# A change to a kernel

A Trainium2 kernel in raw Bass. Each change is traced through the code before it is run; then its result is given, and at the end why.

## The inputs

From the reference program:

~~~python
kernel_name = 'mk_lm_tower_d1_tok_ids512_r4_9efc51'
~~~

The reference program's inputs, by name, type and shape:

~~~text
x: int32 [32, 128]
itok_BS_0_21: int32 [32, 128]
L0_tok_W_embed: float32 [22, 128]
L0_tok_W_proj: float32 [128, 128]
L0_tok_b_proj: float32 [128]
L0_tok_W_gap: float32 [256]
L0_tok_b_gap: float32 [1]
L0_attn_Wq: float32 [8, 16]
L0_attn_Wk: float32 [8, 16]
L0_attn_Wv: float32 [8, 16, 16]
L0_attn_Wm: float32 [128, 128]
L0_ffn_Wg: float32 [128, 8]
L0_ffn_W: float32 [8, 128, 512]
L0_ffn_V: float32 [8, 128, 512]
L0_ffn_W2: float32 [8, 512, 128]
~~~

## The kernel

This version passes the check below. Parts that the changes do not touch are left out, as marked.

~~~python
import concourse.bass as bass
from concourse import mybir
from contextlib import ExitStack
def tower(nc, tok_x, tok_y, we_t, w_proj, b_proj, w_gap, b_gap, iota66, wqk_pl, wv_bd, w_m, w_g, w_up, v_up, w_down,
          eye, below, head_mask, row_consts, rank8, region0, out):
    f32 = mybir.dt.float32
    i32 = mybir.dt.int32
    ALU = mybir.AluOpType
    ACT = mybir.ActivationFunctionType
    AX = mybir.AxisListType
    NB, T, E = 32, 128, 128
    NV = we_t.shape[1]
    H = T // 2
# ... lines 14 to 21 left out
    RING = 3 * ROWS
# ... lines 23 to 29 left out
    with ctx:
# ... lines 31 to 34 left out
        def sem(name):
            return ctx.enter_context(nc.semaphore(name))
# ... lines 37 to 40 left out
        NX, F = 8, 512
        FC = F // 128
        NH, HD = 8, 16
        NQ = NB // 4
        TILES = 2 * NB * T // 128 + NX - 1
        HALF = NB // 2
        EARLY = 2 * HALF * T // 128 - NX + 1
        START, UNROLLED = NB + 1, 40
        TABLE_AT, PADS_AT = HALF + 13, 30
        ROW = E + 2
        YR = 16
        MORE = 3 * NB // 4
# ... lines 53 to 59 stand in the diff
        ADD_AT = {k + 2: q for k, q in READ_AT.items()}
        STORE_AT = {HALF_READ + 7 + 2 * q: q for q in range(HALF // 4 - 1)}
        BEHIND = 14
        SCATTERS_FROM = NB + 16
        EPS = 1e-5
        xd_dram = nc.dram_tensor("xd_dram", (NX * REG + 128, ROW), f32).ap()
        y_dram = nc.dram_tensor("y_dram", (2 * NB * T, E), f32).ap()
        fr, bf16 = mybir.dt.float32r, mybir.dt.bfloat16
        V3 = 3 * NV
        wet_sb = sb("wet_sb", [E, NV])
        wproj_sb = sb("wproj_sb", [E, E])
        bproj_sb = sb("bproj_sb", [E, 1])
        wgap_sb = sb("wgap_sb", [E, 2])
        bgap_sb = sb("bgap_sb", [128, 1])
        iota_sb = sb("iota_sb", [V3, 1])
# ... lines 75 to 80 left out
        h1 = thf
# ... lines 82 to 87 left out
        mask_sb = sb("mask_sb", [128, NH])
# ... lines 89 to 94 left out
        tili = sb("tili", [128, 4, TILES + 8], i32)
# ... lines 96 to 126 left out
        raw_below = al("raw_below", [128, 128])
        tokid = al("tokid", [128, NB, 2], i32)
        bgap2 = al("bgap2", [128, 1])
        zt = al("zt", [E, NV])
        gm = al("gm", [NV, NV + 2])
        gpart = al("gpart", [NV, 3, NV], bf16)
        upart = al("upart", [NV, 3, 2], bf16)
        gleft = al("gleft", [NV, 2, NV])
        uleft = al("uleft", [NV, 2, 2])
        sums4 = al("sums4", [T, 4, NB])
        thr = al("thr", [T, NB, T])
# ... lines 138 to 144 stand in the diff
        stage = [sb(f"stage{k}", [128, F]) for k in range(2)]
        x1 = [sb(f"x1{k}", [T, 4, T]) for k in range(2)]
        xn = [sb(f"xn{k}", [T, 4, T]) for k in range(2)]
        xnt = [sb(f"xnt{k}", [128, 512]) for k in range(2)]
        rden = sb("rden", [128, T])
        heads_sb = sb("heads_sb", [128, 4, T])
        ybuf = sb("ybuf", [T, YR, T])
        ont = [sb(f"ont{k}", [128, 5 * T]) for k in range(2)]
        x3t = sb("x3t", [128, 512])
        sq = [sb(f"sq{k}", [128, 1024]) for k in range(3)]
# ... lines 155 to 158 left out
        qk_k = sb("qk_k", [128, 128])
        qs = [sb(f"qs{k}", [128, 128], fr) for k in range(2)]
        kx = [sb(f"kx{k}", [128, 1024], fr) for k in range(2)]
        va = [sb(f"va{k}", [128, 4, NH, 2 * HD]) for k in range(2)]
# ... lines 163 to 174 left out
        mn = sb("mn", [128, 3, NH])
# ... lines 176 to 185 left out
        tilesf = sb("tilesf", [128, TILES])
        tilf = sb("tilf", [128, 2, TILES])
# ... lines 188 to 197 left out
        yrow = [ybuf[:, k, :] for k in range(YR)]
# ... lines 199 to 201 left out
        dest = sb("dest", [128, YR], i32)
        rowgate = sb("rowgate", [128, YR])
        of_pt = [pt[k // 2][:, 512 * (k % 2):512 * (k % 2) + 512].rearrange("p (b j) -> p b j", j=T) for k in range(4)]
        of_h = [h0q[0][:, :, :], h0q[1][:, :, :], gb[0][:, :, :], xf[:, :, :]]
        ya = [of_pt[q % 4] for q in range(NQ)]
        yb = [of_h[q % 4] for q in range(NQ)]
# ... lines 208 to 246 left out
        s_wv = sem("s_wv")
# ... lines 248 to 268 left out
        s_qk = sem("s_qk")
        s_kx = sem("s_kx")
# ... lines 271 to 273 left out
        s_p = sem("s_p")
        s_ptp = sem("s_ptp")
        s_pta = sem("s_pta")
        s_ptd = sem("s_ptd")
        s_o = sem("s_o")
# ... lines 279 to 297 left out
        s_counts = sem("s_counts")
        s_padw = sem("s_padw")
        s_xr = [sem(f"s_xr{k}") for k in range(4)]
        s_xc = sem("s_xc")
        s_xcp = sem("s_xcp")
        s_up = sem("s_up")
        s_silu = sem("s_silu")
        s_hid = sem("s_hid")
        s_dn = sem("s_dn")
        s_y = sem("s_y")
# ... lines 308 to 313 stand in the diff
        def need(eng, s, n):
            if n > 0:
                eng.wait_ge(s, n)
        def twos(a, b):
            return bass.AP(tensor=a.tensor, offset=a.offset, ap=[a.ap[0], [b.offset - a.offset, 2], [2, H]])
        def linear(r, c):
            return XP[:, r, 2 * c + 1:2 * c + 2]
        def linear_row(r):
            return twos(linear(r, 0), linear(r, 1))
        def cells(t, s, lo, hi):
# ... lines 324 to 338 left out
        def beside(a, b):
            return bass.AP(tensor=a.tensor, offset=a.offset,
# ... lines 341 to 367 left out
        def pair(piece, n, ahead):
            if 0 <= n + ahead < NB:
                piece(n + ahead)
        def quad(piece, n, ahead):
            if (n + ahead) % 4 == 0 and 0 <= n + ahead < NB:
                piece((n + ahead) // 4)
        BACK = dict(moments=(7, 11, 15, 19, 23, 28, 36, 43), roots=(8, 12, 16, 20, 24, 28, 37, 44),
                    norms=(9, 13, 17, 22, 26, 30, 39, 46), turned=(10, 14, 18, 23, 27, 31, 40, 47),
                    inputs=(11, 15, 19, 24, 28, 32, 41, 48), logits=(13, 17, 21, 25, 29, 36, 43, 50),
                    first=(14, 18, 22, 26, 33, 37, 44, 51), second=(14, 18, 22, 26, 34, 38, 45, 52),
# ... lines 378 to 384 stand in the diff
        for group, step in ((6, 50), (7, 59)):
            SENDS.update({(step + i, 0): (group, i // 2, i % 2) for i in range(8)})
        SENT_AT = [max(n for n, half in SENDS if SENDS[n, half][0] == q) + 1 for q in range(NQ)]
        def back(piece, n, at):
            if n in BACK[at]:
                piece(BACK[at].index(n))
        def pta(n):
            return n + (n + 1) // 2
        def ptd(n):
            return n // 2
        def at_tile(k):
            return slice(k, k + 1) if isinstance(k, int) else bass.ds(k, 1)
        def round_of(k, c):
            return 16 * (k // 4 + 1) if isinstance(k, int) else (k - c) * 4 + 16
        def sent_rows(k, w):
            return 16 * (k // YR + 1) if isinstance(k, int) else k - w + 16
        def over(a, n):
            return bass.AP(tensor=a.tensor, offset=a.offset, ap=[a.ap[0], a.ap[1], [0, n]])
        def each(a, n):
            return bass.AP(tensor=a.tensor, offset=a.offset, ap=[a.ap[0], [0, n], a.ap[1]])
        def store_rows(eng, c, first, end, gauge=True, linear=True, last=False):
            for h in range(2):
# ... lines 407 to 411 left out
                for d in range(2):
                    lanes = slice(64 * h + 32 * d, 64 * h + 32 * d + 32)
                    rows = M[lanes, at:at + hi - lo, 1:H + 1] if d else N[lanes, lo % RING:lo % RING + hi - lo, :]
                    if gauge:
                        eng.dma_start(lane_rows(g_dram, d, h, lo, hi), rows).then_inc(s_glst if last else s_lst[c], 16)
# ... lines 417 to 422 left out
        def copied(i, rows):
            return 4 * i + sum(a < rows for a in PARTS[i][:-1])
# ... lines 425 to 428 left out
        def _(sp):
# ... lines 430 to 432 left out
            for k in range(2):
                half = slice(NB * T // 2 * k, NB * T // 2 * (k + 1))
                sp.dma_start(tokx[:, half], tok_x[half].partition_broadcast(V3)).then_inc(s_tokx[k], 16)
# ... lines 436 to 462 left out
            def gauge_rows(first, end):
                sp.wait_ge(s_gauge, STEPS - ROWS + end)
                store_rows(sp, BLKS - 1, first, end, linear=False, last=True)
# ... lines 466 to 491 left out
            def load_gauge(q):
# ... lines 493 to 497 left out
                b = slice(4 * q, 4 * q + 4)
                sp.dma_start(h0q[q % 2][:], g_dram[0, b].rearrange("b i j -> i b j")).then_inc(s_ldq[q % 2], 16)
                sp.dma_start(gb[q % 2][:], g_dram[1, b].rearrange("b i j -> i b j")).then_inc(s_ldq[q % 2], 16)
            def load_linear(q):
# ... lines 502 to 504 left out
                b = slice(4 * q, 4 * q + 4)
                sp.dma_start(xf[:], x_dram[0, b].rearrange("b i j -> i b j")).then_inc(s_ldx, 16)
                sp.dma_start(xb[:], x_dram[1, b].rearrange("b i j -> i b j")).then_inc(s_ldx, 16)
            def load_weights(c):
                kind, e = c // NX, c % NX
                need(sp, s_sq, c - 3)
                sp.dma_start((wup, vup)[kind][:, e, :], (w_up, v_up)[kind][e]).then_inc(s_wu, 16)
# ... lines 512 to 523 left out
            def pad(e):
                sp.wait_ge(s_counts, 1)
                row = sp.value_load(tili[0:1, 2, e:e + 1], min_val=0, max_val=NX * REG)
                sp.dma_start(xd_dram[bass.ds(row, 128), :], padt[:]).then_inc(s_padw, 16)
# ... lines 528 to 531 left out
            def load(k, c):
                row = sp.value_load(tili[0:1, 0, bass.ds(k, 1)] if not isinstance(k, int) else tili[0:1, 0, k:k + 1],
# ... lines 534 to 537 left out
                sp.dma_start(xrow[c], xd_dram[bass.ds(row, 128), :]).then_inc(s_xr[c], 16)
            rows_sent(HALF // 4, 1)
            for k in range(UNROLLED):
                if k == EARLY:
                    rows_sent(MORE // 4, 2)
                load(k, k % 4)
                if 0 <= k - PADS_AT < NX:
                    pad(k - PADS_AT)
            y = y_dram.rearrange("(k b t) e -> k t b e", k=2, t=T)
            def read_back(q):
                b = slice(4 * q, 4 * q + 4)
                if q >= NQ // 2:
                    sp.wait_ge(s_fin, 2 * (q - NQ // 2) + 2)
                sp.dma_start(ya[q], y[0][:, b, :]).then_inc(s_yl[q], 16)
# ... lines 552 to 558 stand in the diff
                    sp.wait_ge(s_ys[w], 16 * len(range(w, tiles, YR)))
            for k in range(UNROLLED, TILES):
                if k == MIDDLE:
                    rows_sent(NQ, 3)
                    sp.wait_ge(s_padw, 16 * (NX + 1))
                load(k, k % 4)
                if k in (HALF_READ, MORE_READ):
                    rows_back(HALF_DONE if k == HALF_READ else MORE_DONE)
                if k in READ_AT:
                    read_back(READ_AT[k])
                if k in STORE_AT:
                    store_out(STORE_AT[k])
# ... lines 571 to 577 stand in the diff
        @block.tensor
        def _(pe):
            pe.wait_ge(s_in, 16 * 6)
            nc.tensor.matmul(ps[:, 0, 0:NV], wproj_sb[:], wet_sb[:], start=True, stop=True).then_inc(s_small, 1)
            pe.wait_ge(s_smallv, 1)
            pe.wait_ge(s_in, 16 * 6)
            nc.tensor.matmul(ps[0:NV, 1, 0:NV], zt[:], zt[:], start=True, stop=True)
            nc.tensor.matmul(ps[0:NV, 1, NV:NV + 2], zt[:], wgap_sb[:], start=True, stop=True).then_inc(s_small, 1)
            pe.wait_ge(s_smallv, 2)
            pe.wait_ge(s_oh, 1)
            for q in range(NQ):
# ... lines 589 to 601 left out
            for b in range(NB):
                of_b = slice(b * T, b * T + T)
# ... lines 604 to 620 left out
                for k in range(4):
                    m = nc.tensor.transpose(ps[:, 0, T * k:T * k + T], xn[q % 2][:, k, :], eye_sb[:])
                m.then_inc(s_xntp, 1)
            def project(q):
                r = q % 2
                pe.wait_ge(s_xnt, q + 1)
                need(pe, s_msk, q - 4)
                for k in range(4):
                    m = nc.tensor.matmul(ps[32 * k:32 * k + 32, 2, 0:T], wqk_sb[:], xnt[r][:, T * k:T * k + T],
                                         start=True, stop=True)
                m.then_inc(s_qkp, 1)
# ... lines 632 to 638 stand in the diff
                                         start=True, stop=True)
                m.then_inc(s_d, 1)
            def turn_and_attend(n):
                turned = n - 1
                q, k = turned // 4, turned % 4
                if n < NB:
                    pe.wait_ge(s_p, n + 1)
                    need(pe, s_pta, pta(n))
                    need(pe, s_ptd, ptd(n))
                if n > 0:
                    need(pe, s_pta, pta(n))
# ... lines 650 to 655 left out
                if n < NB:
                    for h in range(NH):
                        last = nc.tensor.transpose(ps[:, 5 + h // 4, T * (h % 4):T * (h % 4) + T],
                                                   sq[n % 3][:, T * h:T * h + T], eye_sb[:])
                    last.then_inc(s_ptp, 1)
                if n > 0:
                    for h in [*range(0, NH, 2), *range(1, NH, 2)]:
# ... lines 663 to 666 left out
                    for h in [*range(0, NH, 2), *range(1, NH, 2)]:
# ... lines 668 to 670 left out
                    m.then_inc(s_o, 1)
# ... lines 672 to 677 left out
            def merge(q):
                pe.wait_ge(s_on, q + 1)
                for k in range(4):
                    c = slice(T * k, T * k + T)
# ... lines 682 to 690 left out
            def gate_logits(q):
                pe.wait_ge(s_x3t, q + 1)
                pe.wait_ge(s_qk, min(q + 5, NQ))
# ... lines 694 to 699 left out
            def ranks(q):
# ... lines 701 to 703 left out
                for j in range(4):
                    of_batch = msk[:, j, :]
                    m = nc.tensor.matmul(ps[:, 2, 320 + NX * (j + 1):320 + NX * 5], ones_sb[:],
                                         bass.AP(tensor=of_batch.tensor, offset=of_batch.offset,
                                                 ap=[of_batch.ap[0], [0, 4 - j], of_batch.ap[1]]), start=False, stop=(j == 3))
                m.then_inc(s_rkp, 1)
            def column(k, c):
                pe.wait_ge(s_xr[c], round_of(k, c))
                if not (isinstance(k, int) and k < 1):
                    pe.wait_ge(s_xc, k)
                nc.tensor.transpose(ps[:, 6, 0:T], xrow[c][:, 0:E], eye_sb[:]).then_inc(s_xcp, 1)
# ... lines 715 to 721 stand in the diff
                    for n in range(FC):
                        m = nc.tensor.matmul(ps[:, 3 + half, T * n:T * n + T], w[:, T * n:T * n + T], xcol[c % 2],
                                             start=True, stop=True)
                    m.then_inc(s_up, 1)
            def down(k, c, e):
                pe.wait_ge(s_hid, k + 1)
                if k >= 1:
                    pe.wait_ge(s_y, k)
                for n in range(FC):
                    m = nc.tensor.matmul(ps[:, 7, 0:E], hid[c % 2][:, T * n:T * n + T],
                                         wdn[:, bass.ds(e, 1), n, :].rearrange("p e n -> p (e n)"),
# ... lines 733 to 769 left out
            for k in range(UNROLLED, TILES + 1):
                if k < TILES:
                    up(k, k % 4)
                if k + 1 < TILES:
# ... lines 774 to 777 left out
        def _(act):
# ... lines 779 to 781 left out
            for dst, src in ((wqk_sb[:], wqk_pl), (raw_v[:], wv_bd), (raw_m[:], w_m),
                             (wg_sb[:], w_g), (eye_sb[:], eye), (raw_below[:], below), (mask_sb[:], head_mask),
# ... lines 784 to 807 left out
            nc.scalar.activation(bass.AP(tensor=of_ones.tensor, offset=of_ones.offset,
                                         ap=[of_ones.ap[0], of_ones.ap[1], [2, H]]),
                                 bass.AP(tensor=ones.tensor, offset=ones.offset, ap=[ones.ap[0], [0, 6], [1, H]]),
# ... lines 811 to 826 left out
            def to_right_half(i, e):
                of_m, of_x = edge_rows(e)
                if of_m is not None:
                    act.wait_ge(s_row, i * ROWS + of_m)
                    m, m_to = M[0:64, slot_of(i, of_m), H:H + 1], M[64:128, slot_of(i, of_m + SKEW), 0:1]
                if of_x is not None:
                    act.wait_ge(s_lin, i * ROWS + of_x)
                    x, x_to = linear(of_x, H)[0:64], linear(of_x + SKEW, 0)[64:128]
                if of_m is not None and of_x is not None:
                    edge(beside(m_to, x_to), beside(m, x))
                elif of_m is not None:
# ... lines 838 to 874 left out
            def root_second(q):
                if BACK['roots'][q] >= START:
# ... lines 877 to 882 left out
            def values(q):
                need(act, s_o, 4 * q - 4)
# ... lines 885 to 887 left out
                nc.scalar.activation(bass.AP(tensor=v.tensor, offset=v.offset,
                                             ap=[v.ap[0], [4 * HD, 2 * NH], [3 * HD, 2], [1, HD]]),
                                     xn[q % 2][:].rearrange("p b (c j d) -> p (b c) j d", j=2, d=HD),
                                     ACT.Copy).then_inc(s_va, 1)
            def qk_high(q):
                act.wait_ge(s_qkp, q + 1)
                need(act, s_qk, q)
                nc.scalar.activation(qk_hi[:], ps[:, 2, 0:T], ACT.Copy).then_inc(s_qkh, 1)
            def square(n):
                act.wait_ge(s_d, n + 1)
                need(act, s_ptp, n - 2)
                nc.scalar.activation(sq[n % 3][:], ps[:, 3:5, :].rearrange("p a n -> p (a n)"),
                                     ACT.Square, scale=1.0 / HD ** 0.25).then_inc(s_sq, 1)
            def exponentials(n):
                act.wait_ge(s_mn, n + 1)
                for h in range(NH):
                    v = sq[n % 3][:, T * h:T * h + T]
                    m = nc.scalar.activation(v, v, ACT.Exp, bias=mn[:, n % 3, h:h + 1], scale=-1.0)
                m.then_inc(s_p, 1)
            def turned(n):
                act.wait_ge(s_ptp, n + 1)
                need(act, s_o, n - 1)
# ... lines 910 to 912 left out
            def numerators(q):
                act.wait_ge(s_o, 4 * q + 4)
# ... lines 915 to 927 left out
            def columns(k, c):
                act.wait_ge(s_xcp, k + 1)
                if not (isinstance(k, int) and k < 2):
                    act.wait_ge(s_up, 2 * k - 2)
                nc.scalar.activation(xcol[c % 2], ps[:, 6, 0:T], ACT.Copy).then_inc(s_xc, 1)
            def silu(k, c):
                act.wait_ge(s_up, 2 * k + 1)
                if not (isinstance(k, int) and k < 2):
                    act.wait_ge(s_hid, k - 1)
                nc.scalar.activation(act_up[c % 2], ps[:, 3, :], ACT.Silu).then_inc(s_silu, 1)
            def gated(k, w):
                act.wait_ge(s_dn, k + 1)
                act.wait_ge(s_dest, k + 1)
                if not (isinstance(k, int) and k < YR):
                    act.wait_ge(s_ys[w], sent_rows(k, w) - 16)
                nc.scalar.activation(yrow[w], ps[:, 7, 0:E], ACT.Copy, scale=rowgate[:, w:w + 1]).then_inc(s_y, 1)
            def gate_weights_of(k):
                if k in (0, EARLY, MIDDLE):
# ... lines 946 to 963 stand in the diff
                    tile_begins(k, k % 4)
                pair(square, n, 2)
                front(root_first, n, 'norms')
                front(qk_high, n, 'keys')
                front(tokens_high, n, 'high')
                front(posterior, n, 'exps')
                pair(exponentials, n, 1)
                pair(turned, n, 0)
                quad(numerators, n, -4)
                back(root_second, n, 'roots')
                back(inputs, n, 'inputs')
                quad(values, n, 2)
# ... lines 976 to 993 stand in the diff
            pool.wait_ge(s_pad0, 1)
            pool.memset(padt[:, E:E + 1], float(2 * NB * T)).then_inc(s_pad0, 1)
            pool.iota(tili[:, 3, 0:TILES], [[1, TILES]], base=0, channel_multiplier=0)
            pool.memset(ones_sb[:], 1.0).then_inc(s_consts, 1)
            pool.iota(tokid[:], [[T, NB], [NB * T, 2]], base=0, channel_multiplier=1).then_inc(s_consts, 1)
            pool.memset(M[:, :, 0:1], NEG)
            pool.memset(XP[:, :, 1:2], X0)
            pool.memset(XP[:, 0, 2:PAIRS], X0)
            pool.memset(spread_sb[:], 0.0)
            pool.memset(ones_f[:], 1.0).then_inc(s_init, 1)
# ... lines 1004 to 1020 left out
            def differences(s):
# ... lines 1022 to 1024 left out
                pool.tensor_tensor(C3[:, k, :, :].rearrange("p (r d) c -> p r d c", d=2),
                                   bass.AP(tensor=m.tensor, offset=m.offset, ap=[m.ap[0], [H + 1, 2], [1, 2], [1, H]]),
                                   bass.AP(tensor=n.tensor, offset=n.offset, ap=[n.ap[0], [0, 2], [0, 2], [1, H]]),
# ... lines 1028 to 1040 left out
            pool.wait_ge(s_const, 16 * 10)
            for k in range(4):
                eye = eye_sb[:, 2 * k:2 * k + 1]
                of_heads = bass.AP(tensor=eye.tensor, offset=eye.offset, ap=[eye.ap[0], [32, 4], [1, 2], [0, HD]])
                m = pool.tensor_copy(heads_sb[:, k, :].rearrange("p (c j d) -> p c j d", j=2, d=HD), of_heads)
            m.then_inc(s_consts, 1)
            def send(n, half):
                if (n, half) not in SENDS:
                    return
                q, k, j = SENDS[n, half]
                if q < NQ // 2 - 1 and half == 0:
# ... lines 1052 to 1057 stand in the diff
                    pool.wait_ge(s_y, n - START - 1)
                pool.wait_ge(s_slot, q + 1)
                pool.wait_ge(s_x3c, q + 1)
                pool.wait_ge(s_pay, q + 1)
                pool.indirect_dma_start(xd_dram, bass.IndirectOffsetOnAxis(slot[:, q, j, k:k + 1], 0),
                                        pay[q % 3][:, k, j, :], None).then_inc(s_sc[2 * k + j], 16)
            def inputs_normed(q):
                pool.wait_ge(s_hs, q + 1)
                for k in range(4):
                    m = pool.tensor_scalar(h1[:, 4 * q + k, :], h0q[q % 2][:, k, :], hs[:, q % 2, 0, k:k + 1],
                                           hs[:, q % 2, 1, k:k + 1], ALU.mult, ALU.add)
                m.then_inc(s_hx, 1)
# ... lines 1070 to 1077 stand in the diff
            def sent(q):
                if q + 2 >= NQ:
                    return
                for k in range(8):
# ... lines 1082 to 1091 stand in the diff
            for n in STEPS_OF_ATTENTION:
                front(keys_of_heads, n, 'keys')
# ... lines 1094 to 1104 stand in the diff
                scatter(k, k % YR)
        @block.vector
        def _(dve):
            chain = [0]
            def link(ins):
                chain[0] += 1
                ins.then_inc(s_dv, 1)
                dve.wait_ge(s_dv, chain[0])
            V_ = nc.vector
            dve.wait_ge(s_small, 1)
            V_.tensor_scalar(zt[:], ps[:, 0, 0:NV], bproj_sb[:, 0:1], None, ALU.add).then_inc(s_smallv, 1)
# ... lines 1116 to 1128 left out
            for k in range(2):
                half = slice(NB * T // 2 * k, NB * T // 2 * (k + 1))
                dve.wait_ge(s_tokx[k], 16)
                V_.tensor_scalar(ohx[:, half], tokx[:, half], iota_sb[:, 0:1], None, ALU.is_equal).then_inc(s_oh, 1)
# ... lines 1133 to 1137 left out
            link(V_.tensor_scalar(bgap2[:], bgap_sb[:], -2.0, None, ALU.mult))
            dve.wait_ge(s_small, 3)
            of_tokens = ps[:, 0, 0:3 * NB]
            V_.tensor_reduce(sums4[:], bass.AP(tensor=of_tokens.tensor, offset=of_tokens.offset,
                                               ap=[of_tokens.ap[0], [0, 4], [3, NB], [1, 3]]), AX.X, ALU.add).then_inc(s_sums, 1)
            dve.wait_ge(s_small, 4)
            V_.tensor_scalar(n2a[:], ps[:, 0, T:T + 1], -2.0 / T, bgap2[:, 0:1], ALU.mult, ALU.add).then_inc(s_gap, 1)
# ... lines 1145 to 1153 left out
            for i in range(BLKS):
# ... lines 1155 to 1161 left out
                def weigh(k):
# ... lines 1163 to 1167 left out
                    nc.vector.tensor_tensor(twos(u[:, 0:1], u[:, 1:2]), linear_row(k), weights_of(i * ROWS + k)[:, 0:2, ::2],
                                            ALU.mult).then_inc(s_weigh, 1)
# ... lines 1170 to 1180 left out
                def sum_of_row(k):
# ... lines 1182 to 1187 left out
                    nc.vector.tensor_tensor_scan(XP[:, k + 1, 2:PAIRS], weights_of(s)[:, 2, :], U[:, k % 2, :], linear(k + 1, 0),
                                                 ALU.mult, ALU.add).then_inc(s_lin, 1)
# ... lines 1190 to 1198 left out
                if i < BLKS - 1:
                    def from_row(t, r):
                        a = t[:, slot_of(i, ROWS) + r, :]
                        return bass.AP(tensor=a.tensor, offset=a.offset, ap=[a.ap[0], [1, H + 2]])
                    def from_linear(r):
                        a = linear(r, 0)
                        return bass.AP(tensor=a.tensor, offset=a.offset, ap=[a.ap[0], [2, H + 2]])
# ... lines 1206 to 1210 left out
                    nc.vector.tensor_scalar(te[:], ye[:], -float(X0_BITS), LN2 / ONE, ALU.add, ALU.mult).then_inc(s_ren, 1)
# ... lines 1212 to 1216 left out
            ends = slice(64, 96)
# ... lines 1218 to 1223 left out
            link(V_.tensor_scalar(tz[ends, :], yz[ends, :], -float(X0_BITS), LN2 / ONE, ALU.add, ALU.mult))
# ... lines 1225 to 1227 left out
            V_.scalar_tensor_tensor(zdiag[ends, :],
                                    bass.AP(tensor=total.tensor, offset=total.offset, ap=[total.ap[0], [0, NB]]),
                                    mz[ends, 0:1], eye_sb[ends, ends], ALU.add, ALU.mult).then_inc(s_zd, 1)
            dve.wait_ge(s_zp, 1)
            link(V_.tensor_scalar(nvt[:], ps[:, 0, 0:NB], -1.0, LNX0, ALU.mult, ALU.add))
# ... lines 1233 to 1239 left out
            def posterior(q):
                h = h0q[q % 2]
                dve.wait_ge(s_ldx, 32 * (q + 2))
                link(V_.scalar_tensor_tensor(xf[:], xf[:], 1.0 / X0, xb[:, :, ::-1], ALU.mult, ALU.mult))
                dve.wait_ge(s_half, q + 1)
                V_.tensor_tensor(h[:], xf[:], h[:], ALU.mult).then_inc(s_h0, 1)
            def moments(c, src):
# ... lines 1247 to 1253 left out
                if c == 0:
                    link(m)
                    m = V_.scalar_tensor_tensor(var[:, 0, 1, :], var[:, 0, 0, :], EPS, mv[:, 0, :, 1], ALU.mult, ALU.add)
                m.then_inc(s_var[c], 1)
            def inverse_roots(q, c, n):
                y, r, t = var[:, c, 0:n, :], r1[:, c, 0:n, :], nwt[:, 0:n, :]
                dve.wait_ge(s_root[c], q + 1)
                link(V_.scalar_tensor_tensor(t, r, -0.5, r, ALU.mult, ALU.mult))
                link(V_.tensor_tensor(t, t, y, ALU.mult))
                link(V_.scalar_tensor_tensor(r, t, 1.5, r, ALU.add, ALU.mult))
# ... lines 1264 to 1266 left out
            def first_norms(q):
# ... lines 1268 to 1271 left out
                V_.scalar_tensor_tensor(hs[:, q % 2, 1, :], mv[:, 0, :, 0], -1.0, r1[:, 0, 0, :], ALU.mult, ALU.mult).then_inc(s_hs, 1)
                need(dve, s_va, q - 1)
                need(dve, s_xntp, q - 1)
                for k in range(4):
                    m = V_.tensor_scalar(xn[q % 2][:, k, :], h[:, k, :], mv[:, 0, k, 0:1], r1[:, 0, 1, k:k + 1],
                                         ALU.subtract, ALU.mult)
                m.then_inc(s_xn, 1)
            def queries_keys(q):
                dve.wait_ge(s_qkh, q + 1)
                need(dve, s_d, 4 * q - 4)
# ... lines 1282 to 1289 stand in the diff
                V_.tensor_reduce(mn[:, n % 3, :], sq[n % 3][:].rearrange("p (h s) -> p h s", s=T), AX.X, ALU.min).then_inc(s_mn, 1)
            def turned(n):
                if n % 2:
                    dve.wait_ge(s_ptp, n + 1)
                    need(dve, s_o, n - 1)
                    V_.tensor_copy(pt[n % 2][:, 512:1024], ps[:, 6, :]).then_inc(s_ptd, 1)
            def denominators(q):
                dve.wait_ge(s_num, 2 * q + 1)
                need(dve, s_bc, q)
                V_.reciprocal(rden[:], ont[q % 2][:, 0:T]).then_inc(s_rden, 1)
            def normalise(q):
                dve.wait_ge(s_bc, q + 1)
                V_.tensor_tensor(ont[q % 2][:, T:5 * T], ont[q % 2][:, T:5 * T], ps[:, 1, :], ALU.mult).then_inc(s_on, 1)
            def residual(q):
                dve.wait_ge(s_rp, q + 1)
                dve.wait_ge(s_hx, q + 1)
                b = slice(4 * q, 4 * q + 4)
                V_.tensor_tensor(h1[:, b, :], h1[:, b, :], ps[:, 1, :].rearrange("p (b j) -> p b j", j=T),
                                 ALU.add).then_inc(s_h1, 1)
            def second_moments(q):
                dve.wait_ge(s_h1, q + 1)
                moments(1, lambda k: h1[:, 4 * q + k, :])
            def second_norms(q):
                inverse_roots(q, 1, 1)
                need(dve, s_sent, q - 2)
                for k in range(4):
                    m = V_.tensor_scalar(pay[q % 3][:, k, 0, 0:E], h1[:, 4 * q + k, :], mv[:, 1, k, 0:1], r1[:, 1, 0, k:k + 1],
                                         ALU.subtract, ALU.mult)
                m.then_inc(s_x3, 1)
            def pick(src, k):
                link(V_.tensor_reduce(top[:, k, :], src, AX.X, ALU.max))
                link(V_.tensor_tensor(eq[:], src, over(top[:, k, :], NX), ALU.is_equal))
                link(V_.tensor_tensor(eq[:], eq[:], each(rank8_sb[:], 4), ALU.mult))
                link(V_.tensor_reduce(first[:], eq[:], AX.X, ALU.max))
                link(V_.tensor_tensor(ohk[:, k], each(rank8_sb[:], 4), over(first[:], NX), ALU.is_equal))
# ... lines 1325 to 1329 left out
            def choose_second(q):
                link(V_.scalar_tensor_tensor(lg2[:], ohk[:, 0], -1e30, logits(), ALU.mult, ALU.add))
# ... lines 1332 to 1334 left out
            def read_ranks(q):
# ... lines 1336 to 1338 left out
                V_.tensor_tensor(rank[:], ps[:, 2, 320:320 + 4 * NX].rearrange("p (b e) -> p b e", e=NX), each(run[:, q, :], 4), ALU.add)
                V_.tensor_tensor(run[:, q + 1, :], ps[:, 2, 320 + 4 * NX:320 + 5 * NX], run[:, q, :], ALU.add).then_inc(s_rkc, 1)
            def places(q):
                dve.wait_ge(s_rkc, q + 1)
                both = ohk[:, :, :, :].rearrange("p j b e -> p j (b e)")
                link(V_.tensor_tensor(both, both, each(rank[:].rearrange("p b e -> p (b e)"), 2), ALU.mult))
                link(V_.tensor_reduce(slotf[:], ohk[:], AX.X, ALU.add))
                V_.tensor_copy(slot[:, q], slotf[:]).then_inc(s_slot, 1)
            def gate_weights(q):
                V_.tensor_copy(pay[q % 3][:, :, :, E:E + 1].rearrange("p b j o -> p b (j o)"), tokf[:, 4 * q:4 * q + 4, :])
                weights = [pay[q % 3][:, :, j, E + 1:ROW].rearrange("p b o -> p (b o)") for j in range(2)]
                dve.wait_ge(s_ex, q + 1)
                if q < NQ // 2:
                    link(V_.tensor_scalar(gate[:, 0, :], gate[:, 1, :], 1.0, None, ALU.add))
                    link(V_.reciprocal(weights[0], gate[:, 0, :]))
                    V_.tensor_tensor(weights[1], weights[0], gate[:, 1, :], ALU.mult).then_inc(s_pay, 1)
                else:
                    V_.tensor_scalar(weights[0], gate[:, 1, :], -0.5, 0.5, ALU.mult, ALU.add)
                    V_.tensor_scalar(weights[1], gate[:, 1, :], 0.5, 0.5, ALU.mult, ALU.add).then_inc(s_pay, 1)
            counts, tiles, ends, jump, starts = (tl[:, k, :] for k in range(5))
            def tile_experts(first, count, kinds, ends, past):
                at = slice(0, count)
                reached = past[:, 0:count * kinds].rearrange("p (t e) -> p t e", e=kinds)
                link(V_.tensor_tensor(reached, over(tilesf[:, at], kinds), each(ends, count), ALU.is_ge))
                link(V_.tensor_reduce(tilf[:, 0, at], reached[:, :, 0:kinds - 1], AX.X, ALU.add))
                for e in range(NX - 1, kinds - 1, NX):
                    others = reached[:, :, e:e + 1].rearrange("p t o -> p (t o)")
                    link(V_.scalar_tensor_tensor(tilf[:, 0, at], others, -float(NX), tilf[:, 0, at], ALU.mult, ALU.add))
                V_.tensor_copy(tili[:, 1, first:first + count], tilf[:, 0, at])
            def tile_jumps(gap, count, kinds, past):
                at = slice(0, count)
                reached = past[:, 0:count * kinds].rearrange("p (t e) -> p t e", e=kinds)
                link(V_.tensor_tensor(reached, reached, each(gap, count), ALU.mult))
                link(V_.tensor_reduce(tilf[:, 1, at], reached, AX.X, ALU.add))
            def table_constants():
                V_.memset(ones24[:], 1.0)
                link(V_.tensor_copy(tilesf[:], tili[:, 3, 0:TILES]))
            def early_counts():
# ... lines 1377 to 1381 left out
                link(V_.tensor_scalar(jump, tiles, -1.0, float(REG // 128), ALU.mult, ALU.add))
                link(V_.tensor_tensor_scan(ends, ones24[:, 0:NX], tiles, 0.0, ALU.mult, ALU.add))
            def early_tiles():
                tile_experts(0, EARLY, NX, ends, past1)
                tile_jumps(jump, EARLY, NX, past1)
                at = slice(0, EARLY)
                link(V_.tensor_tensor(tilf[:, 1, at], tilf[:, 1, at], tilesf[:, at], ALU.add))
                V_.tensor_scalar(tili[:, 0, at], tilf[:, 1, at], 128.0, None, ALU.mult).then_inc(s_table, 1)
            def early_done():
                link(V_.tensor_tensor(starts, ends, tiles, ALU.subtract))
                link(V_.tensor_scalar(starts, starts, -1.0, float(EARLY), ALU.mult, ALU.add))
# ... lines 1393 to 1398 left out
            def segments(kinds):
                to, of, gap = upto[:, 0:kinds], begin[:, 0:kinds], jump2[:, 0:kinds]
                V_.tensor_scalar(gap, to, -1.0, float(REG // 128), ALU.mult, ALU.add)
                link(V_.tensor_tensor(size2[:, 0:kinds], to, of, ALU.subtract))
                link(V_.tensor_tensor_scan(end2[:, 0:kinds], ones24[:, 0:kinds], size2[:, 0:kinds], 0.0, ALU.mult, ALU.add))
                link(V_.tensor_tensor(jump2[:, 0:kinds - 1], jump2[:, 0:kinds - 1], begin[:, 1:kinds], ALU.add))
                V_.tensor_scalar(jump2[:, NX - 1:kinds - NX:NX], jump2[:, NX - 1:kinds - NX:NX], -float(NX * REG // 128), None, ALU.add)
            def list_rows(first, end, kinds):
                tile_jumps(jump2[:, 0:kinds], end - first, kinds, past2)
                at = slice(0, end - first)
                link(V_.scalar_tensor_tensor(tilf[:, 1, at], tilf[:, 1, at], begin[:, 0:1], tilesf[:, at], ALU.add, ALU.add))
                V_.tensor_scalar(tili[:, 0, first:end], tilf[:, 1, at], 128.0, float(NX * REG),
                                 ALU.mult, ALU.min).then_inc(s_table, 1)
            def middle_counts():
                dve.wait_ge(s_rkc, MORE // 4)
                rounded(upto[:, NX:2 * NX], MORE // 4, False)
# ... lines 1415 to 1420 left out
            def middle_done():
                link(V_.tensor_tensor(end2[:, 0:2 * NX], end2[:, 0:2 * NX], size2[:, 0:2 * NX], ALU.subtract))
                link(V_.tensor_scalar(end2[:, 0:2 * NX], end2[:, 0:2 * NX], -1.0, float(MIDDLE - EARLY), ALU.mult, ALU.add))
# ... lines 1424 to 1426 left out
            def whole_tiles():
                rounded(upto[:, 0:NX], HALF // 4, True)
                rounded(upto[:, NX:2 * NX], MORE // 4, True)
# ... lines 1430 to 1439 left out
            def last_tiles():
                tile_experts(MIDDLE, TILES - MIDDLE, 3 * NX, end2[:], past2)
            def last_rows():
                list_rows(MIDDLE, TILES, 3 * NX)
            def hidden(k, c):
                dve.wait_ge(s_silu, k + 1)
                dve.wait_ge(s_up, 2 * k + 2)
                if not (isinstance(k, int) and k < 2):
                    dve.wait_ge(s_dn, k - 1)
                V_.tensor_tensor(hid[c % 2], act_up[c % 2], ps[:, 4, :], ALU.mult).then_inc(s_hid, 1)
            def destination(k, c, w):
                dve.wait_ge(s_xr[c], round_of(k, c))
                if not (isinstance(k, int) and k < YR):
                    dve.wait_ge(s_ys[w], sent_rows(k, w) - 16)
                V_.tensor_copy(rowgate[:, w:w + 1], xrow[c][:, E + 1:ROW])
                V_.tensor_copy(dest[:, w:w + 1], xrow[c][:, E:E + 1]).then_inc(s_dest, 1)
            def up_weights_of(k):
                if k in (0, EARLY, MIDDLE):
# ... lines 1458 to 1472 stand in the diff
                    dve_tile(k, k % 4, k % YR)
                if n == START + 1:
                    normalise(NQ - 1)
                pair(nearest, n, 2)
                back(read_ranks, n, 'read')
                front(queries_keys, n, 'keys')
                quad(residual, n, -7)
                back(second_moments, n, 'moments')
                front(log_posterior, n, 'logs')
                pair(turned, n, 0)
# ... lines 1483 to 1488 left out
                front(posterior, n, 'product')
                front(first_moments, n, 'moments')
                quad(denominators, n, -4)
                back(places, n, 'read')
                back(gate_weights, n, 'weights')
                for at, part in ((0, table_constants), (TABLE_AT, early_counts), (TABLE_AT, early_tiles),
                                 (NB + 9, early_done), (NB + 10, middle_counts), (NB + 12, middle_tiles),
                                 (NB + 14, middle_done), (NB + 18, whole_tiles), (NB + 24, all_counts),
                                 (NB + 25, last_counts), (NB + 26, last_tiles), (NB + 27, last_rows)):
                    if n == at:
# ... lines 1499 to 1504 stand in the diff
                V_.tensor_tensor(h1[:, b, :], h1[:, b, :], ya[q], ALU.add).then_inc(s_fin, 1)
                dve.wait_ge(s_fin, 2 * q + 1)
                V_.tensor_tensor(h1[:, b, :], h1[:, b, :], yb[q], ALU.add).then_inc(s_fin, 1)
            for k in range(UNROLLED, TILES):
# ... lines 1509 to 1516 stand in the diff
    from concourse import mybir
    from concourse.bass_utils import run_bass_kernel_spmd as run
    nc = bacc.Bacc("TRN2", target_bir_lowering=False, num_devices=1)
    x = np.asarray(inputs["x"])
    y = np.asarray(inputs["itok_BS_0_21"])
    laid = {
        "tok_x": x.reshape(-1), "tok_y": y.reshape(-1),
        "we_t": np.asarray(inputs["L0_tok_W_embed"]).T,
        "w_proj": np.asarray(inputs["L0_tok_W_proj"]),
        "b_proj": np.asarray(inputs["L0_tok_b_proj"]).reshape(-1, 1),
# ... lines 1527 to 1531 left out
    NH, HD = wq.shape
    wqk_pl = np.zeros((128, 32), wq.dtype)
    wv_bd = np.zeros((128, 128), wv.dtype)
    for h in range(NH):
        r = slice(HD * h, HD * h + HD)
        for part in range(2):
            wqk_pl[r, NH * part + h] = wq[h]
            wqk_pl[r, NH * (2 + part) + h] = wk[h]
# ... lines 1540 to 1542 left out
    part = p % 32 // NH
    q_or_k = part // 2
    laid.update({
# ... lines 1546 to 1550 left out
        "head_mask": (p[:, None] % NH == np.arange(NH)).astype(f),
# ... lines 1552 to 1564 left out
~~~

## The check

Each version is built for the chip and then run in the instruction-level simulator with its race detector on. The run must end, and the outputs must be finite and agree with the reference within bounds. A version can fail by a data race, a semaphore race, a deadlock, NaN or inf, wrong values, a read of memory that it has not written, or a refusal by the build. The simulator fills memory that was never written with NaN and refuses most reads of bytes that still belong to an earlier tile. The race detector takes semaphore waits and drains, with what follows from them, as order. Queue order serves between TensorE's matmuls and transposes, except in the row-tile case below; on another engine it does not order a compute instruction's write after an earlier compute instruction's read, whatever the distance. It also counts as data races, when nothing orders them, two engines on one PSUM bank and 32-partition quadrant, reads included; two matmuls from different row tiles of one tiling mode into one bank and quadrant; and two Pool instructions in which different Q7 cores both read or both write the same 16 partitions, the cores being counted from each operand's start partition. A wait on an engine's compute instruction covers its earlier compute instructions. Most reads of SBUF or PSUM bytes last written under another tensor's name are refused, padding included.

## Change 1, to the kernel above

~~~diff
--- before.py
+++ after.py
@@ -53,7 +53,7 @@
         MIDDLE = 2 * MORE * T // 128 - NX + 1
         HALF_DONE = MIDDLE + NX
         MORE_DONE = 2 * MORE * T // 128 + NX - 1
-        HALF_READ = HALF_DONE + 10
+        HALF_READ = HALF_DONE + 11
         MORE_READ = MORE_DONE + 12
         READ_AT = {**{HALF_READ + 2 * q: q for q in range(HALF // 4)},
                    **{MORE_READ + q - HALF // 4: q for q in range(HALF // 4, MORE // 4)}}
@@ -138,7 +138,7 @@
         align.close()
         wspace = sb("wspace", [128, 4 * NX, F])
         wup, vup = wspace[:, 0:NX, :], wspace[:, NX:2 * NX, :]
-        wtile = [wspace[:, 2 * NX + 2 * k:2 * NX + 2 * k + 2, :] for k in range(2)]
+        wtile = [wspace[:, 2 * NX + 2 * k:2 * NX + 2 * k + 2, :] for k in range(4)]
         wdn = sb("wdn", [128, NX, FC, E])
         h0q1 = sb("h0q1", [T, 4, T])
         gb1 = sb("gb1", [T, 4, T])
@@ -308,6 +308,7 @@
         s_dest = sem("s_dest")
         s_ys = [sem(f"s_ys{k}") for k in range(YR)]
         s_yl = [sem(f"s_yl{q}") for q in range(NQ)]
+        s_yh = [sem(f"s_yh{q}") for q in range(2)]
         s_fin = sem("s_fin")
         s_sc = [sem(f"s_sc{k}") for k in range(8)]
         block = ctx.enter_context(nc.Block())
@@ -378,7 +379,7 @@
                     ranks=(15, 19, 23, 27, 35, 39, 46, 53), gates=(15, 19, 23, 27, 35, 39, 47, 54),
                     read=(16, 20, 24, 28, 36, 40, 48, 55), weights=(16, 20, 24, 28, 36, 40, 49, 56))
         SENDS = {(BACK['weights'][q] + 1 + k, j): (q, k, j) for q in range(NQ // 2 - 1) for k in range(4) for j in range(2)}
-        SENDS.update({(BACK['weights'][3] + 1 + k // 2, 2 + 2 * (k % 2) + j): (3, k, j) for k in range(4) for j in range(2)})
+        SENDS.update({(BACK['weights'][3] + 1 + i // 3, 2 + i % 3): (3, i // 2, i % 2) for i in range(8)})
         for group, step in ((4, 37), (5, 42)):
             places = ((0, 0), (0, 1), (1, 0), (2, 0), (2, 1), (3, 0), (4, 0), (4, 1))
             SENDS.update({(step + later, half): (group, i // 2, i % 2) for i, (later, half) in enumerate(places)})
@@ -552,7 +553,7 @@
                 sp.dma_start(yb[q], y[1][:, b, :]).then_inc(s_yl[q], 16)
             def store_out(q):
                 b = slice(4 * q, 4 * q + 4)
-                sp.wait_ge(s_fin, 2 * q + 2)
+                sp.wait_ge(s_fin, 2 * q + 2 if q < MORE // 4 else NQ + q + 1)
                 sp.dma_start(out[b].rearrange("b i j -> i b j"), h1[:, b, :]).then_inc(s_out, 16)
             def rows_back(tiles):
                 for w in range(YR):
@@ -571,7 +572,11 @@
             for q in range(HALF // 4 - 1, MORE // 4):
                 store_out(q)
             rows_back(TILES)
-            read_back(NQ - 2)
+            sp.wait_ge(s_fin, NQ)
+            for q in range(NQ - 2, NQ):
+                sp.dma_start(ya[q], y[0][:, 4 * q:4 * q + 4, :]).then_inc(s_yl[q], 16)
+            for q in range(NQ - 2, NQ):
+                sp.dma_start(yb[q], y[1][:, 4 * q:4 * q + 4, :]).then_inc(s_yh[q - NQ + 2], 16)
             for q in range(MORE // 4, NQ):
                 store_out(q)
             sp.wait_ge(s_out, 16 * NQ)
@@ -632,7 +637,7 @@
             def distances(n):
                 q, k = n // 4, n % 4
                 g = slice(32 * k, 32 * k + 32)
-                pe.wait_ge(s_kx, q + 1)
+                pe.wait_ge(s_kx, q + 2)
                 need(pe, s_sq, n)
                 for c in range(2):
                     m = nc.tensor.matmul(ps[:, 3 + c, :], qs[q % 2][g, :], kx[q % 2][g, 512 * c:512 * c + 512],
@@ -715,7 +720,7 @@
             def up(k, c):
                 pe.wait_ge(s_xc, k + 1)
                 for half, (free, copied_to) in enumerate(((s_silu, s_wg), (s_hid, s_wv))):
-                    w = wtile[c % 2][:, half, :]
+                    w = wtile[c][:, half, :]
                     pe.wait_ge(copied_to, k + 1)
                     if k >= 1:
                         pe.wait_ge(free, k)
@@ -946,18 +951,19 @@
                     act.wait_ge(s_wu, 16 * CHUNKS)
                     act.wait_ge(s_table, (0, EARLY, MIDDLE).index(k) + 1)
                 e = act.value_load(tili[0:1, 1, k:k + 1], min_val=0, max_val=NX - 1)
-                need(act, s_up, 2 * k - 3)
-                nc.scalar.activation(wtile[k % 2][:, 0, :], wup[:, bass.ds(e, 1), :].rearrange("p e f -> p (e f)"),
+                need(act, s_up, 2 * k - 7)
+                nc.scalar.activation(wtile[k % 4][:, 0, :], wup[:, bass.ds(e, 1), :].rearrange("p e f -> p (e f)"),
                                      ACT.Copy).then_inc(s_wg, 1)
             def tile_begins(k, c, tail=0):
                 if tail < 2:
                     silu(k, c)
                 if tail < 1:
-                    gate_weights_of(k + 1)
                     columns(k + 1, (c + 1) % 4)
             def tile_ends(k, w, head=False):
                 if not (head and k < 1):
                     gated(k - 1, (w + YR - 1) % YR)
+                if k + 2 < TILES:
+                    gate_weights_of(k + 2)
             for n in STEPS_OF_ATTENTION:
                 k = n - START
                 if 0 <= k < UNROLLED:
@@ -976,18 +982,13 @@
                 back(gates, n, 'gates')
                 if n == START - 1:
                     gate_weights_of(0)
+                    gate_weights_of(1)
                     columns(0, 0)
                 if 0 <= k < UNROLLED:
                     tile_ends(k, k % YR, head=True)
             for k in range(UNROLLED, TILES + 1):
                 tile_begins(k, k % 4, tail=max(0, k - TILES + 2))
                 tile_ends(k, k % YR)
-            for w in range(YR):
-                act.wait_ge(s_ys[w], 16 * len(range(w, TILES, YR)))
-            act.wait_ge(s_fin, NQ)
-            last = slice(4 * NQ - 4, 4 * NQ)
-            for k, back_rows in enumerate((ya[NQ - 1], yb[NQ - 1])):
-                act.dma_start(back_rows, y_dram.rearrange("(k b t) e -> k t b e", k=2, t=T)[k][:, last, :]).then_inc(s_yl[NQ - 1], 16)
         @block.gpsimd
         def _(pool):
             pool.memset(padt[:], 0.0).then_inc(s_pad0, 1)
@@ -1052,6 +1053,12 @@
                     pool.wait_ge(s_ptp, n + 1)
                 elif q < NQ // 2 - 1:
                     pool.wait_ge(s_o, n)
+                elif half == 2:
+                    pool.wait_ge(s_p, min(n + 2, NB))
+                elif half == 3:
+                    pool.wait_ge(s_ptp, n + 1)
+                elif half == 4:
+                    pool.wait_ge(s_o, n)
                 elif n > NB and half == 0:
                     pool.wait_ge(s_silu, n - START + 1)
                 elif n > NB:
@@ -1070,8 +1077,9 @@
             def keys_of_heads(q):
                 pool.wait_ge(s_qk, q + 1)
                 need(pool, s_d, 4 * q - 4)
-                pool.tensor_tensor(kx[q % 2][:].rearrange("p (h s) -> p h s", s=T), each(qk_k[:], NH),
-                                   over(mask_sb[:], T), ALU.mult).then_inc(s_kx, 1)
+                heads = slice(0, NH // 2 if q == 0 else NH)
+                pool.tensor_tensor(kx[q % 2][:].rearrange("p (h s) -> p h s", s=T)[:, heads, :], each(qk_k[:], heads.stop),
+                                   over(mask_sb[:, heads], T), ALU.mult).then_inc(s_kx, 1)
             def copy_inputs(q):
                 pool.wait_ge(s_x3, q + 1)
                 pool.tensor_copy(pay[q % 3][:, :, 1, 0:E], pay[q % 3][:, :, 0, 0:E]).then_inc(s_x3c, 1)
@@ -1082,10 +1090,13 @@
                     pool.wait_ge(s_sc[k], 16 * q + 16)
                 pool.engine_nop().then_inc(s_sent, 1)
             def rows_before_scatter(k):
-                return k + 14 if k < 18 else max(k + 1, 32 + 2 * (k - 18) // 3)
+                return k + 15 if k < 18 else max(k + 1, 33 + 2 * (k - 18) // 3)
             def scatter(k, w):
                 pool.wait_ge(s_dest, k + 1)
-                pool.wait_ge(s_y, rows_before_scatter(k))
+                rows = rows_before_scatter(k)
+                pool.wait_ge(s_y, rows)
+                if k > 0 and rows_before_scatter(k - 1) == rows:
+                    pool.wait_ge(s_silu, min(rows + 2, TILES))
                 pool.nop(nofuse=True)
                 pool.indirect_dma_start(y_dram, bass.IndirectOffsetOnAxis(dest[:, w:w + 1], 0), yrow[w], None,
                                         bounds_check=2 * NB * T - 1, oob_is_err=False).then_inc(s_ys[w], 16)
@@ -1094,11 +1105,12 @@
                 for q in range(NQ):
                     if n == SENT_AT[q]:
                         sent(q)
+                for place in range(2, 5):
+                    send(n, place)
                 back(copy_inputs, n, 'turned')
                 front(inputs_normed, n, 'norms')
                 send(n, 0)
-                for place in range(1, 6):
-                    send(n, place)
+                send(n, 1)
                 if n >= SCATTERS_FROM:
                     scatter(n - SCATTERS_FROM, (n - SCATTERS_FROM) % YR)
             for k in range(START + UNROLLED - SCATTERS_FROM, TILES):
@@ -1282,8 +1294,13 @@
                 link(V_.scalar_tensor_tensor(qk_x[:], qk_hi[:].bitcast(f32), rowc_sb[:, 0:1], ps[:, 2, 0:T],
                                              ALU.mult, ALU.add))
                 V_.tensor_scalar(qs[q % 2][:], qk_x[:], rowc_sb[:, 1:2], rowc_sb[:, 2:3], ALU.mult, ALU.add)
-                need(dve, s_kx, q)
+                need(dve, s_kx, q and q + 1)
                 V_.tensor_scalar(qk_k[:], qk_x[:], rowc_sb[:, 3:4], rowc_sb[:, 4:5], ALU.mult, ALU.add).then_inc(s_qk, 1)
+                if q == 0:
+                    dve.wait_ge(s_qk, 1)
+                    heads = slice(NH // 2, NH)
+                    V_.tensor_tensor(kx[0][:].rearrange("p (h s) -> p h s", s=T)[:, heads, :], each(qk_k[:], NH // 2),
+                                     over(mask_sb[:, heads], T), ALU.mult).then_inc(s_kx, 1)
             def nearest(n):
                 dve.wait_ge(s_sq, n + 1)
                 need(dve, s_p, n - 2)
@@ -1458,15 +1475,15 @@
                     dve.wait_ge(s_wu, 16 * CHUNKS)
                     dve.wait_ge(s_table, (0, EARLY, MIDDLE).index(k) + 1)
                 e = dve.value_load(tili[0:1, 1, k:k + 1], min_val=0, max_val=NX - 1)
-                need(dve, s_up, 2 * k - 2)
-                V_.tensor_copy(wtile[k % 2][:, 1, :], vup[:, bass.ds(e, 1), :].rearrange("p e f -> p (e f)")).then_inc(s_wv, 1)
+                need(dve, s_up, 2 * k - 6)
+                V_.tensor_copy(wtile[k % 4][:, 1, :], vup[:, bass.ds(e, 1), :].rearrange("p e f -> p (e f)")).then_inc(s_wv, 1)
             def dve_tile(k, c, w, tail=0):
-                if tail < 1:
-                    up_weights_of(k + 1)
                 if tail < 2:
                     hidden(k, c)
                 if tail < 2:
                     destination(k, c, w)
+                if k + 2 < TILES:
+                    up_weights_of(k + 2)
             for n in STEPS_OF_ATTENTION:
                 k = n - START
                 if 0 <= k < UNROLLED:
@@ -1499,6 +1516,7 @@
                         part()
                 if n == START - 1:
                     up_weights_of(0)
+                    up_weights_of(1)
             def add_rows(q):
                 b = slice(4 * q, 4 * q + 4)
                 dve.wait_ge(s_yl[q], 32)
@@ -1509,8 +1527,13 @@
                 dve_tile(k, k % 4, k % YR, tail=max(0, k - TILES + 2))
                 if k in ADD_AT:
                     add_rows(ADD_AT[k])
-            for q in range(MORE // 4, NQ):
-                add_rows(q)
+            for half, landed in ((ya, s_yl[NQ - 2:NQ]), (yb, s_yh)):
+                for q in range(MORE // 4, NQ):
+                    b = slice(4 * q, 4 * q + 4)
+                    dve.wait_ge(landed[q - MORE // 4], 16)
+                    if half is yb:
+                        dve.wait_ge(s_fin, 2 * NQ - 4 + q - MORE // 4 + 1)
+                    V_.tensor_tensor(h1[:, b, :], h1[:, b, :], half[q], ALU.add).then_inc(s_fin, 1)
 def kernel(**inputs):
     import numpy as np
     import concourse.bacc as bacc
~~~

### Trace

1. The hunks in order.
- `HALF_READ` becomes `HALF_DONE + 11`. `READ_AT`, `ADD_AT` and `STORE_AT` are built from it.
- `wtile` goes from 2 to 4 slots in `wspace`.
- `s_yh` adds two semaphores.
- `SENDS` for group 3 uses three places a step.
- `store_out` waits on another `s_fin` value for q 6 and 7.
- The SP tail reads groups 6 and 7 itself, into `ya`/`yb` on `s_yl`/`s_yh`.
- `distances` waits `s_kx >= q + 2`.
- `up` reads `wtile[c]`.
- ACT `gate_weights_of` runs two tiles ahead into slot `k % 4`, and the ACT DMA tail is removed.
- Pool gets new waits for places 2 to 4, half of `kx[0]`, later scatter counts and a new send order.
- DVE writes the other half of `kx[0]`, copies up-weights two ahead, and gets a new tail of adds.

2. Numbers for the first hunk. `TILES` = 64 + 7 = 71. `MIDDLE` = 48 - 8 + 1 = 41, `HALF_DONE` = 49, `MORE_DONE` = 55, `MORE_READ` = 67. `HALF_READ` was 59 and is 60. `READ_AT` has 60, 62, 64, 66 for q 0..3 and 67, 68 for q 4, 5, with no key collision. `ADD_AT` has 62, 64, 66, 68, 69, 70. The DVE loop `range(UNROLLED, TILES)` reaches 70, so all six adds run.

3. The same hunk, for the stores: do all keys of `STORE_AT` stay inside the SP loop? The unchanged line is `STORE_AT = {HALF_READ + 7 + 2 * q: q for q in range(HALF // 4 - 1)}`, with q = 0, 1, 2. Before, the keys were 66, 68, 70. Now they are 67, 69, 71. SP runs `for k in range(UNROLLED, TILES)`, so k is 40..70. At k = 67 it issues `store_out(0)`, at k = 69 `store_out(1)`, and k = 71 is never reached. The following loop is `for q in range(HALF // 4 - 1, MORE // 4)`, which is q = 3, 4, 5. Then `range(MORE // 4, NQ)` gives 6 and 7. Nothing issues `store_out(2)`.

4. What that does: each `store_out` adds 16 to `s_out`. Seven run, giving 112. SP then executes `sp.wait_ge(s_out, 16 * NQ)`, which is 128. No other printed line increments `s_out`, and before the change eight stores gave exactly 128. The wait cannot be met. Batches 8 to 11 of `out` would also stay unwritten, but the wait comes first.

5. `wtile`: slot 3 ends at index 16 + 8 = 24 of 32, within `wspace`. Does the reuse hold? Slot `k % 4` was last read by `up(k - 4)`, whose halves raise `s_up` to 2k - 7 and 2k - 6. ACT needs 2k - 7 for half 0 and DVE 2k - 6 for half 1, which match exactly. Tiles 0 and 1 come at `START - 1`, then k + 2 up to 70, so each tile is copied once. Whether indices 20 to 23 carry another view is in lines left out.

6. Table waits with the greater lead: `gate_weights_of(25)` now runs at n = 56, and its second table part is made at about n = 44. `gate_weights_of(41)` runs at n = 72, after `last_rows` at n = 59. Tile 0 at n = 32 follows `early_tiles` at n = 29. ACT and DVE both wait for `s_table`. No cycle appears: `silu(k)` needs weights k, issued two tiles earlier.

7. `s_kx`: group 0 gives one increment from Pool and one from DVE, so it reaches 2, and group q then reaches q + 2. Could group 1's Pool increment stand in for a half of group 0? Pool waits `s_qk >= 2`, and DVE raises that only after `need(dve, s_kx, q and q + 1)`, which is 2. So the wait has one meaning. `qk_k` is read by DVE after `dve.wait_ge(s_qk, 1)`, and its overwrite waits for both readers. Pool uses heads 0..3 and DVE 4..7, so the writes are disjoint. DVE's read of `mask_sb` rests on a constants wait that is not printed.

8. Sends of group 3: steps 29, 30, 31, places 2..4, with eight entries ending at (31, 3). At n = 29 place 2 waits `s_p >= 31`, which `exponentials(30)` gives at ACT's n = 29. At n = 31 it waits 32, the maximum. Place 3 waits `s_ptp >= n + 1` and place 4 waits `s_o >= n`, both reachable. The send order change moves them ahead of `copy_inputs` for later groups only, since group 3 was copied at n = 23.

9. Scatters: `gated(k)` waits for scatter k - 16, which needs `s_y` of at most k. For scatter 0 it is 15, for 17 it is 32 (at most 33), for 18 it is 33 (at most 34), for 50 it is 33 + 21 = 54, and for 70 it is 71. All hold. The new silu wait fires first at k = 19, where rows are 33 twice: `s_silu >= 35`, which is `silu(34)`, issued before `gated(33)` and not held by it beyond scatter 17. It is met.

10. The tail: SP waits `s_fin >= 8`, so adds 0..3 are finished, and the buffers shared by q 2, 3 and q 6, 7 are free. `rows_back(TILES)` covers every scatter. DVE adds raise `s_fin` to 13, 14 for `ya`, then 15, 16 for `yb`, whose waits are 13 and 14. The stores wait 15 and 16, which fits. The removed ACT block issued only the last read, and SP now issues it. `s_yl[6]` and `s_yl[7]` get 16 and DVE waits 16.

11. Weighing: the waits of the other hunks close on printed lines, apart from the unseen `wspace` aliases and the constants wait. The lost `store_out(2)` happens on every schedule and leaves SP at 112 of 128. The forecast is a hang at SP's final wait.

Verdict before the run: it deadlocks (chance of passing: 3 in 100).

### Result

The version deadlocked.

~~~text
DeadlockException: Deadlock detected!
simulate(): machine quiescent with 5 timeline(s) still parked — deadlock:
  Core 0: SP is stuck at I-16945 (UnconditionalBranch, just after kernel.py:557): s_out (Sem141) is 112 and must be >= 128. Everything found on this core that adds to it has run; SP I-1630 (DMACopy, kernel.py:557) is the last in program order.
  Core 0: DVE is stuck at I-16955 (EventSemaphore, just after kernel.py:1536): barrier_Pool_Activation_PE_DVE_SP_release (Sem97) is 0 and must be >= 1. PL I-16960 (EventSemaphore) would add 4, but comes 1 instruction after I-16959, where PL is stuck.
  Core 0: PE is stuck at I-16953 (EventSemaphore, just after kernel.py:736): barrier_Pool_Activation_PE_DVE_SP_release (Sem97) is 0 and must be >= 1. PL I-16960 (EventSemaphore) would add 4, but comes 1 instruction after I-16959, where PL is stuck.
  Core 0: ACT is stuck at I-16951 (EventSemaphore, just after kernel.py:948): barrier_Pool_Activation_PE_DVE_SP_release (Sem97) is 0 and must be >= 1. PL I-16960 (EventSemaphore) would add 4, but comes 1 instruction after I-16959, where PL is stuck.
  Core 0: PL is stuck at I-16959 (EventSemaphore, just after kernel.py:1101): barrier_Pool_Activation_PE_DVE_SP_gather (Sem96) is 3 and must be >= 4. SP I-16956 (Drain, just after kernel.py:557) would add 1, but comes 1 instruction after I-16945, where SP is stuck.
~~~

## Trying a fix

Steps 3 and 4 already found this fault. The message's `s_out` at 112 of 128 is their seven stores against `16 * NQ`; the four other parked engines wait only on the closing barrier behind SP. A repair must bring the third `STORE_AT` key back into the loop, leaving `HALF_READ` alone.

~~~diff
--- before.py
+++ after.py
@@ -59,5 +59,5 @@
                    **{MORE_READ + q - HALF // 4: q for q in range(HALF // 4, MORE // 4)}}
         ADD_AT = {k + 2: q for k, q in READ_AT.items()}
-        STORE_AT = {HALF_READ + 7 + 2 * q: q for q in range(HALF // 4 - 1)}
+        STORE_AT = {HALF_READ + 6 + 2 * q: q for q in range(HALF // 4 - 1)}
         BEHIND = 14
         SCATTERS_FROM = NB + 16
~~~

The keys become 66, 68 and 70, so eight stores bring `s_out` to 128. Those stores wait for `s_fin` 2, 4 and 6, raised by adds after DVE tiles 62, 64 and 66, whose rows SP has already loaded, so no cycle appears. The closing adds and their counts look consistent. The remaining risk is a race or wrong value that the hang hid, perhaps through the wider `wtile`, which rests on left-out lines. Chance of passing: 85 in 100.

The patched version passed the check.

The run confirms that the eighth store lets SP finish; it was not run on a chip. The patch cures the fault and keeps the later `HALF_READ`. It gives up one loop step between each of the first three adds and its store: four now, five before change 1. In place of the patch, starting the later store loop at `HALF // 4 - 2` would serve too, so a repair need not bring the third key back into the loop. No run tested the other hunks alone, so none is proven by itself.

## Why change 1 failed

The deciding rule comes from the code: `sp.wait_ge(s_out, 16 * NQ)` counts a store for every group, and a dictionary key outside the loop issues nothing, silently. Before the change the last key of `STORE_AT` was 70, the loop's last trip.

A chip would be harmed too (not run). The missing DMA is absent from the program, and the Trainium skill's page "Debugging Trainium Hangs" lists an unsatisfiable semaphore wait as a usual cause of a hang.

The trace in hindsight. The forecast was right, and step 3 decided it by running the keys against the loop's end. The numbers of step 4 hold. One line of step 1 is wrong and bears on nothing: `store_out` waits on another `s_fin` value for q 6 alone, 15 in place of 14, while q 7 waits for 16 as before.

The message shows ACT, PE, DVE and Pool at the closing barrier. That settles the progress questions of steps 6, 8, 9 and 10: their waits on those engines were met in this run. The doubt that rested on left-out lines about other views of `wspace` in step 5 is not fully settled by the deadlock. The patched version keeps those lines and passed, so they cause no failure under this check.

To carry over. When a change shifts a constant that step-keyed tables are built from, recompute every derived key against the loop's last trip, and count the issued DMAs against the final semaphore wait.
